# A change to a kernel

A Trainium2 kernel in Tile for eight cores. Each change is traced through the code before it is run; then its result is given, and at the end why.

## The inputs

From the reference program:

~~~python
kernel_name = 'mk_flamingo_gated_d1_seqx_r4_7b7fe6'
~~~

The reference program's inputs, by name, type and shape, before any split over the cores:

~~~text
x: bfloat16 [2, 1024, 256]
ctx_768: bfloat16 [2, 154, 192]
g_xattn: bfloat16 [1]
g_ffn: bfloat16 [1]
L0_xattn_Wq: bfloat16 [256, 1024]
L0_xattn_Wk: bfloat16 [192, 1024]
L0_xattn_Wv: bfloat16 [192, 1024]
L0_xattn_Wo: bfloat16 [1024, 256]
L0_xattn_bo: bfloat16 [256]
L0_ffn_ln_gamma: bfloat16 [256]
L0_ffn_ln_beta: bfloat16 [256]
L0_ffn_router_w: bfloat16 [8, 256]
L0_ffn_gate_up_w: bfloat16 [8, 1024, 256]
L0_ffn_down_w: bfloat16 [8, 256, 512]
~~~

## The kernel

This version passes the check below.

~~~python
import math
from concourse import bass, dve_ops, mybir
from concourse.masks import make_identity, make_upper_triangular
AF = mybir.ActivationFunctionType
ALU = mybir.AluOpType
AX = mybir.AxisListType
BF = mybir.dt.bfloat16
F32 = mybir.dt.float32
I32 = mybir.dt.int32
ET = mybir.EngineType
GROUPS = [list(range(8))]
CORES = ("core_a", "core_b", "hbm")
def input_shard_spec():
    return {
        "x": ("core_a", ("core_b", "hbm"), None),
        "ctx_768": ("core_a", None, None),
        "L0_ffn_gate_up_w": (None, CORES, None),
        "L0_ffn_down_w": (None, CORES, None),
    }
def kernel(tc, ins, outs):
    nc = tc.nc
    out = outs[0]
    pe, act, dve, pool = nc.tensor, nc.scalar, nc.vector, nc.gpsimd
    with tc.sbuf_pool(name="sb", bufs=1) as sb, tc.sbuf_pool(name="wk", bufs=2) as wk, \
            tc.psum_pool(name="ps", bufs=1) as ps:
        def bank(dt=F32):
            return ps.tile([128, 512 if dt == F32 else 1024], dt, name="ps_a", tag="a", bufs=7)
        def half(dt=F32):
            return ps.tile([128, 256 if dt == F32 else 512], dt, name="ps_h", tag="a", bufs=7)
        x_sb = sb.tile([128, 2, 256], BF, name="x_sb")
        c_sb = sb.tile([77, 2, 192], BF, name="c_sb")
        wq = sb.tile([128, 2, 1024], BF, name="wq")
        wkk = sb.tile([96, 2, 1024], BF, name="wkk")
        wv = sb.tile([96, 2, 1024], BF, name="wv")
        wo = sb.tile([128, 8, 256], BF, name="wo")
        wg = sb.tile([128, 8, 256], BF, name="wg")
        wd = sb.tile([128, 2, 512], BF, name="wd")
        rw = sb.tile([8, 256], BF, name="rw")
        bob = sb.tile([128, 256], BF, name="bob")
        gab = sb.tile([128, 256], BF, name="gab")
        beb = sb.tile([128, 256], BF, name="beb")
        gg = sb.tile([128, 2], BF, name="gg")
        def row(name, n):
            return ins[name][:].rearrange("(o d) -> o d", o=1).to_broadcast([128, n])
        nc.sync.dma_start(out=x_sb[:], in_=ins["x"][0].rearrange("(t p) d -> p t d", p=128))
        nc.scalar.dma_start(out=c_sb[:], in_=ins["ctx_768"][0].rearrange("(c p) d -> p c d", p=77))
        nc.sync.dma_start(out=wkk[:], in_=ins["L0_xattn_Wk"][:, :].rearrange("(c p) d -> p c d", p=96))
        nc.scalar.dma_start(out=wq[:], in_=ins["L0_xattn_Wq"][:, :].rearrange("(c p) d -> p c d", p=128))
        nc.sync.dma_start(out=wg[:], in_=ins["L0_ffn_gate_up_w"][:, :, :].rearrange("e f d -> f e d"))
        nc.scalar.dma_start(out=wv[:], in_=ins["L0_xattn_Wv"][:, :].rearrange("(c p) d -> p c d", p=96))
        nc.sync.dma_start(out=wd[:], in_=ins["L0_ffn_down_w"][:, :, :].rearrange("(b e) d f -> (e d) b f", b=2))
        nc.sync.dma_start(out=wo[:], in_=ins["L0_xattn_Wo"][:, :].rearrange("(c p) d -> p c d", p=128))
        nc.sync.dma_start(out=gg[:, 0:1], in_=row("g_xattn", 1))
        nc.sync.dma_start(out=gg[:, 1:2], in_=row("g_ffn", 1))
        nc.sync.dma_start(out=bob[:], in_=row("L0_xattn_bo", 256))
        nc.sync.dma_start(out=rw[:], in_=ins["L0_ffn_router_w"][:, :])
        nc.sync.dma_start(out=gab[:], in_=row("L0_ffn_ln_gamma", 256))
        nc.sync.dma_start(out=beb[:], in_=row("L0_ffn_ln_beta", 256))
        every = [sb.tile([128, 8, 2, 384], BF, name=f"every{q}") for q in range(4)]
        sent = [sb.tile([128, 2, 384], BF, name=f"sent{q}") for q in range(4)]
        gat = [sb.tile([128, 8, 256], BF, name=f"gat{t}") for t in range(2)]
        of = out[:, :, :].rearrange("b (r t p) d -> t p (b r) d", r=4, t=2, p=128)
        cm = tc.collective(replica_groups=GROUPS, sems=6,
                           shared_outs=[e[:] for e in every] + [g[:] for g in gat])
        with cm as cc, tc.manual_schedule(engines={ET.PE, ET.Activation, ET.DVE, ET.Pool}):
            warm = sb.tile([128, 512], BF, name="warm")
            dve.memset(warm[:], 0.0)
            wact = sb.tile([128, 1], F32, name="wact")
            act.activation(wact[:], warm[:, 0:1], AF.Exp)
            ident = sb.tile([128, 128], BF, name="ident")
            make_identity(nc, ident[:])
            mhalf = sb.tile([128, 2], F32, name="mhalf")
            dve.memset(mhalf[:], -0.5)
            ctxT = sb.tile([96, 2, 160], BF, name="ctxT")
            dve.memset(ctxT[:, :, 154:160], 0.0)
            kT = sb.tile([128, 8, 160], BF, name="kT")
            dve.memset(kT[:, :, 154:160], 0.0)
            vA = sb.tile([128, 16, 65], BF, name="vA")
            dve.memset(vA[:, :, 64:65], 1.0)
            vR = sb.tile([128, 4, 65], BF, name="vR")
            dve.memset(vR[:, :, 64:65], 0.0)
            for j in range(4):
                dve.memset(vR[32 * j:32 * j + 26, :, 64:65], 1.0)
            onec = sb.tile([128, 1], BF, name="onec")
            dve.memset(onec[:], 1.0)
            fourc = sb.tile([128, 1], BF, name="fourc")
            dve.memset(fourc[:], 4.0)
            top2 = sb.tile([128, 2, 8], F32, name="top2")
            dve.memset(top2[:], 3e38)
            def busy(n):
                wm = bank()
                for i in range(n):
                    pe.matmul(wm[:], warm[:, 0:128], warm[:], start=True, stop=True)
            busy(6)
            st = sb.tile([128, 2, 6], F32, name="st0")
            mv = sb.tile([128, 2, 2], F32, name="mv0")
            for t in range(2):
                dve.bn_stats(out=st[:, t, :], in_=x_sb[:, t, :])
            for t in range(2):
                dve.bn_aggr(out=mv[:, t, :], in_=st[:, t, :])
            ve = sb.tile([128, 2], F32, name="ve0")
            dve.tensor_scalar(out=ve[:], in0=mv[:, :, 1], scalar1=1e-5, scalar2=None, op0=ALU.add)
            rs = sb.tile([128, 2], F32, name="rs0")
            pool.tensor_tensor(out=rs[:], in0=ve[:], in1=mhalf[:], op=ALU.pow)
            tp = half(BF)
            for c in range(2):
                for k in range(2):
                    pe.transpose(tp[0:96, k * 256 + c * 78:k * 256 + c * 78 + 77],
                                 c_sb[:, c, k * 96:(k + 1) * 96], ident[0:77, 0:77])
            for c in range(2):
                dve.tensor_copy(
                    out=ctxT[:, :, c * 77:c * 77 + 77],
                    in_=tp[0:96, 0:512].rearrange("p (k n) -> p k n", k=2)[:, :, c * 78:c * 78 + 77])
            busy(1)
            upper = sb.tile([128, 128], BF, name="upper")
            make_upper_triangular(nc, upper[:], val=1.0, diag=True)
            iota_f = sb.tile([128, 128], BF, name="iota_f")
            iota_i = sb.tile([128, 128], I32, name="iota_i")
            pool.iota(iota_i[:], pattern=[[1, 128]], base=1, channel_multiplier=0)
            pool.tensor_copy(out=iota_f[:], in_=iota_i[:])
            iota_p = sb.tile([128, 1], F32, name="iota_p")
            iota_j = sb.tile([128, 1], I32, name="iota_j")
            pool.iota(iota_j[:], pattern=[[1, 1]], base=1, channel_multiplier=1)
            pool.tensor_copy(out=iota_p[:], in_=iota_j[:])
            NH = 3
            xe_sb, hd_sb = [], []
            for i in range(NH):
                xe_sb.append(sb.tile([128, 2, 128], BF, name=f"xe{i}"))
                hd_sb.append(sb.tile([128, 128, 4], BF, name=f"hd{i}"))
                pool.memset(hd_sb[i][:], 0.0)
            def project_k(g):
                p_ = bank()
                n = min(3, 8 - 3 * g)
                for i in range(n):
                    p = 3 * g + i
                    for k in range(2):
                        pe.matmul(p_[:, i * 154:(i + 1) * 154], wkk[:, k, p * 128:(p + 1) * 128],
                                  ctxT[:, k, 0:154], start=(k == 0), stop=(k == 1))
                act.activation(kT[:, 3 * g:3 * g + n, 0:154],
                               p_[:, 0:n * 154].rearrange("p (a n) -> p a n", a=n), AF.Copy)
            xnT = sb.tile([128, 2, 256], BF, name="xnT")
            xn = sb.tile([128, 2, 256], BF, name="xn")
            qT = sb.tile([128, 8, 256], BF, name="qT")
            def project_q(t, g, on_act):
                ts = slice(t * 128, (t + 1) * 128)
                p_ = bank()
                for i in range(4):
                    p = 4 * g + i
                    for k in range(2):
                        pe.matmul(p_[:, i * 128:(i + 1) * 128], wq[:, k, p * 128:(p + 1) * 128],
                                  xnT[:, k, ts], start=(k == 0), stop=(k == 1))
                dst, src = qT[:, 4 * g:4 * g + 4, ts], p_[:].rearrange("p (a n) -> p a n", a=4)
                if on_act:
                    act.activation(dst, src, AF.Copy, scale=0.125)
                else:
                    dve.tensor_scalar(out=dst, in0=src, scalar1=0.125, scalar2=None, op0=ALU.mult)
            def project_v(hf):
                p_ = bank()
                for k in range(2):
                    pe.matmul(p_[:], ctxT[:, k, 0:128], wv[:, k, hf * 512:(hf + 1) * 512],
                              start=(k == 0), stop=(k == 1))
                dve.tensor_copy(out=vA[:, hf * 8:hf * 8 + 8, 0:64], in_=p_[:].rearrange("p (h c) -> p h c", h=8))
            def project_rest():
                p_ = bank()
                for hf in range(2):
                    for j in range(4):
                        c0 = hf * 512 + j * 128
                        for k in range(2):
                            pe.matmul(p_[32 * j:32 * j + 32, hf * 128:hf * 128 + 128], ctxT[:, k, 128:160],
                                      wv[:, k, c0:c0 + 128], start=(k == 0), stop=(k == 1))
                dve.tensor_copy(out=vR[:, :, 0:64], in_=p_[:, 0:256].rearrange("p (a c) -> p a c", a=4))
            def flip_gate_up(q, on_act):
                tp = half(BF)
                for i in range(2):
                    for k in range(2):
                        pe.transpose(tp[:, (2 * i + k) * 128:(2 * i + k + 1) * 128],
                                     wg[:, 2 * q + i, k * 128:(k + 1) * 128], ident[:])
                dst, src = sent[q][:, :, 0:256], tp[:, 0:512].rearrange("p (e n) -> p e n", e=2)
                if on_act:
                    act.activation(dst, src, AF.Copy)
                else:
                    dve.tensor_copy(out=dst, in_=src)
            def flip_down(b, on_act):
                tp = half(BF)
                for j in range(4):
                    pe.transpose(tp[:, j * 128:(j + 1) * 128], wd[:, b, j * 128:(j + 1) * 128], ident[:])
                tv = tp[:, 0:512].rearrange("p (j e d) -> p e j d", j=4, e=4)
                for q in range(2):
                    dst = sent[2 * b + q][:, :, 256:384].rearrange("p e (j d) -> p e j d", j=4)
                    if on_act:
                        act.activation(dst, tv[:, 2 * q:2 * q + 2], AF.Copy)
                    else:
                        dve.tensor_copy(out=dst, in_=tv[:, 2 * q:2 * q + 2])
            def send_weights(q):
                n = cc.remote_dma_broadcast_einops(every[q][:], sent[q][:], remote_sem=cc.sems[q],
                                                   repeat="R p e f -> S p R e f")
                cc.wait_inc(cc.sems[q], n, acquire=[every[q][:]])
            PTs = [sb.tile([128, 2, 2, 4, 128], BF, name=f"PT{t}") for t in range(2)]
            PRs = [sb.tile([128, 2, 2, 128], BF, name=f"PR{t}") for t in range(2)]
            def scores_rest(t):
                ts = slice(t * 128, (t + 1) * 128)
                R = [bank() for _ in range(2)]
                for p in range(8):
                    j, g2 = p % 4, p // 4
                    for s in range(2):
                        pe.matmul(R[s][32 * j:32 * j + 32, g2 * 128:(g2 + 1) * 128],
                                  kT[64 * s:64 * s + 64, p, 128:160], qT[64 * s:64 * s + 64, p, ts],
                                  start=True, stop=True)
                for s in range(2):
                    act.activation(PRs[t][:, s].rearrange("p a n -> p (a n)"), R[s][:, 0:256], AF.Exp)
            def scores(t, g2):
                ts = slice(t * 128, (t + 1) * 128)
                S = [bank() for _ in range(2)]
                for i in range(4):
                    p = 4 * g2 + i
                    for s in range(2):
                        pe.matmul(S[s][:, i * 128:(i + 1) * 128], kT[64 * s:64 * s + 64, p, 0:128],
                                  qT[64 * s:64 * s + 64, p, ts], start=True, stop=True)
                for s in range(2):
                    act.activation(PTs[t][:, g2, s].rearrange("p a n -> p (a n)"), S[s][:], AF.Exp)
            tg = sb.tile([128, 2], F32, name="tg")
            rT = sb.tile([128, 2, 8], BF, name="rT")
            xb = sb.tile([128, 2, 256], F32, name="xb")
            lb = sb.tile([128, 8], F32, name="lb")
            beT = sb.tile([128, 256], BF, name="beT")
            def small_vectors():
                tp = half(BF)
                for k in range(2):
                    pe.transpose(tp[:, k * 16:k * 16 + 8], rw[:, k * 128:(k + 1) * 128], ident[0:8, 0:8])
                tpv = tp[:, 0:32].rearrange("p (k n) -> p k n", k=2)
                dve.tensor_copy(out=rT[:], in_=tpv[:, :, 0:8])
                tp = half(BF)
                for k in range(2):
                    pe.transpose(tp[:, k * 128:(k + 1) * 128], beb[:, k * 128:(k + 1) * 128], ident[:])
                act.activation(beT[:], tp[:, 0:256], AF.Copy)
            def router_bias():
                B = half()
                for k in range(2):
                    pe.matmul(B[:, 0:8], beT[:, k * 128:(k + 1) * 128], rT[:, k, :], start=(k == 0), stop=(k == 1))
                act.activation(lb[:], B[:, 0:8], AF.Copy)
            bt = sb.tile([128, 256], F32, name="bt")
            def add_bias():
                pool.tensor_scalar(out=bt[:], in0=bob[:], scalar1=tg[:, 0:1], scalar2=None, op0=ALU.mult)
                for t in range(2):
                    pool.tensor_tensor(out=xb[:, t, :], in0=bt[:], in1=x_sb[:, t, :], op=ALU.add)
            x1s = [sb.tile([128, 256], F32, name=f"x1_{t}") for t in range(2)]
            ons = [sb.tile([128, 16, 64], BF, name=f"on{t}") for t in range(2)]
            oTs = [sb.tile([128, 8, 128], BF, name=f"oT{t}") for t in range(2)]
            rcs = sb.tile([128, 2, 16], F32, name="rcs")
            def attend(t):
                on, oT, rc = ons[t], oTs[t], rcs[:, t]
                onf = on[:].rearrange("p h c -> p (h c)")
                on5 = on[:].rearrange("p (g j s) c -> p g j s c", g=2, j=4)
                for j in range(4):
                    O = bank()
                    for i in range(4):
                        g, s = divmod(i, 2)
                        pe.matmul(O[:, i * 65:i * 65 + 65], PTs[t][:, g, s, j, :], vA[:, 8 * g + 2 * j + s, :],
                                  start=(i == 0), stop=False, skip_group_check=True)
                    for i in range(4):
                        g, s = divmod(i, 2)
                        pe.matmul(O[:, i * 65:i * 65 + 65], PRs[t][32 * j:32 * j + 32, s, g, :],
                                  vR[32 * j:32 * j + 32, i, :], start=False, stop=(i == 3), skip_group_check=True)
                    yield
                    Ov = O[:, 0:260].rearrange("p (g s c) -> p g s c", g=2, s=2)
                    dve.reciprocal(out=rc[:, 4 * j:4 * j + 4].rearrange("p (g s) -> p g s", g=2), in_=Ov[:, :, :, 64])
                    if t == 1 and j % 2 == 0:
                        for i in range(4):
                            act.activation(on5[:, i // 2, j, i % 2], O[:, i * 65:i * 65 + 64], AF.Copy,
                                           scale=rc[:, 4 * j + i:4 * j + i + 1])
                        yield
                        continue
                    dve.tensor_tensor(out=on5[:, :, j], in0=Ov[:, :, :, 0:64],
                                      in1=rc[:, 4 * j:4 * j + 4].rearrange("p (g s) -> p g s", g=2)[:, :, :, None]
                                      .to_broadcast([128, 2, 2, 64]), op=ALU.mult)
                    yield
                for hf in range(2):
                    tp = half(BF)
                    for c in range(4):
                        c4 = 4 * hf + c
                        pe.transpose(tp[:, c * 128:(c + 1) * 128], onf[:, c4 * 128:(c4 + 1) * 128], ident[:])
                    if t == 1 and hf == 0:
                        act.activation(oT[:, 4 * hf:4 * hf + 4].rearrange("p a n -> p (a n)"), tp[:, 0:512], AF.Copy)
                    else:
                        dve.tensor_copy(out=oT[:, 4 * hf:4 * hf + 4].rearrange("p a n -> p (a n)"), in_=tp[:, 0:512])
                    yield
            xf = sb.tile([128, 2, 256], BF, name="xf")
            xg = sb.tile([128, 2, 256], BF, name="xg")
            xgT = sb.tile([128, 2, 256], BF, name="xgT")
            xz = sb.tile([128, 2, 256], F32, name="xz")
            ss = sb.tile([128, 2], F32, name="ss")
            sq = sb.tile([128, 256], BF, name="sq")
            ve1 = sb.tile([128, 2, 2], F32, name="ve1")
            rr = sb.tile([128, 2, 2], F32, name="rr")
            su = sb.tile([128, 2], F32, name="su")
            lc = sb.tile([128, 2, 8], F32, name="lc")
            top = sb.tile([128, 2, 8], F32, name="top")
            nm = sb.tile([128, 2], F32, name="nm")
            ex = sb.tile([128, 2, 8], F32, name="ex")
            sm = sb.tile([128, 2], F32, name="sm")
            rest = sb.tile([128, 2, 8], F32, name="rest")
            mask = sb.tile([128, 2, 8], BF, name="mask")
            pos = sb.tile([128, 2, 8], F32, name="pos")
            posb = sb.tile([128, 2, 8], BF, name="posb")
            pr = sb.tile([128, 2, 8], F32, name="pr")
            cnt = sb.tile([1, 24], I32, name="cnt")
            ST = sb.tile([128, 2, 8, 128], BF, name="ST")
            flat = "p t e -> p (t e)"
            def now(eng, ins_of):
                return ins_of()
            Ws = {}
            def project_out(t, do):
                for c in range(8):
                    do(pe, lambda: pe.matmul(Ws[t][:, 0:256], oTs[t][:, c, :], wo[:, c, :], start=(c == 0), stop=(c == 7)))
            tps, Ls = {}, {}
            def residual(t):
                dve.scalar_tensor_tensor(out=x1s[t][:], in0=Ws[t][:, 0:256], scalar=tg[:, 0:1], in1=xb[:, t, :],
                                         op0=ALU.mult, op1=ALU.add, accum_out=su[:, t:t + 1])
                dve.tensor_scalar(out=su[:, t:t + 1], in0=su[:, t:t + 1], scalar1=-1.0 / 256, scalar2=None, op0=ALU.mult)
            def centre(t):
                dve.scalar_tensor_tensor(out=xg[:, t], in0=x1s[t][:], scalar=su[:, t:t + 1], in1=gab[:],
                                         op0=ALU.add, op1=ALU.mult)
                act.activation(sq[:], x1s[t][:], AF.Square, bias=su[:, t:t + 1], accum_out=ss[:, t:t + 1])
            def flip_x(t):
                tps[t] = half(BF)
                for k in range(2):
                    pe.transpose(tps[t][:, k * 128:(k + 1) * 128], xg[:, t, k * 128:(k + 1) * 128], ident[:])
            def flipped_x(t):
                dve.tensor_copy(out=xgT[:, t], in_=tps[t][:, 0:256])
            def rescale(t):
                dve.tensor_scalar(out=ve1[:, t, 1:2], in0=ss[:, t:t + 1], scalar1=(1.0 + 1e-5) / 256, scalar2=1e-10,
                                  op0=ALU.mult, op1=ALU.add)
                dve.tensor_scalar(out=ve1[:, t, 0:1], in0=ss[:, t:t + 1], scalar1=1.0 / 256, scalar2=1e-5,
                                  op0=ALU.mult, op1=ALU.add)
                for i in (1, 0):
                    pool.tensor_tensor(out=rr[:, t, i:i + 1], in0=ve1[:, t, i:i + 1], in1=mhalf[:, 0:1], op=ALU.pow)
            def route(t):
                Ls[t] = L = half()
                for k in range(2):
                    pe.matmul(L[:, 0:8], xgT[:, t, k * 128:(k + 1) * 128], rT[:, k, :], start=(k == 0), stop=(k == 1))
            flags = [sb.tile([1, 1], I32, name=f"flag{t}") for t in range(2)]
            def check_range(t):
                cl = wk.tile([128, 16], F32, name="cl")
                gd = wk.tile([128, 16], BF, name="gd")
                dve.tensor_scalar(out=cl[:], in0=rcs[:, t], scalar1=1e-30, scalar2=1e20, op0=ALU.max, op1=ALU.min)
                yield
                dve.tensor_tensor(out=gd[:], in0=cl[:], in1=rcs[:, t], op=ALU.is_equal)
                yield
                F = half()
                pe.matmul(F[0:1, 0:16], onec[:], gd[:], start=True, stop=True)
                yield
                dve.tensor_reduce(out=flags[t][:], in_=F[0:1, 0:16], axis=AX.X, op=ALU.min)
                yield
            vR2 = sb.tile([32, 2, 4, 2, 65], BF, name="vR2")
            sP = sb.tile([128, 2, 160], BF, name="sP")
            sT = sb.tile([128, 2, 128], BF, name="sT")
            sR = sb.tile([32, 2, 128], BF, name="sR")
            qp = sb.tile([128, 128], BF, name="qp")
            kp = sb.tile([128, 154], BF, name="kp")
            vp = sb.tile([128, 2, 65], BF, name="vp")
            vrp = sb.tile([32, 2, 65], BF, name="vrp")
            sm3 = sb.tile([128, 6], F32, name="sm3")
            def attend_less_max(t):
                ts = slice(t * 128, (t + 1) * 128)
                for j in range(4):
                    dve.tensor_copy(out=vR2[:, :, j], in_=vR[32 * j:32 * j + 32].rearrange("p (g s) c -> p g s c", g=2))
                vRf = vR2[:].rearrange("p g j s c -> p (g j s) c")
                with tc.For_i(0, 8) as p:
                    S = ps.tile([128, 512], F32, name="ps_y", tag="y", bufs=1)
                    tp = half(BF)
                    dve.tensor_copy(out=qp[:], in_=qT[:, bass.ds(p, 1), ts].rearrange("p a n -> p (a n)"))
                    dve.tensor_copy(out=kp[:], in_=kT[:, bass.ds(p, 1), 0:154].rearrange("p a n -> p (a n)"))
                    dve.tensor_copy(out=vp[:], in_=vA[:, bass.ds(p * 2, 2), :])
                    dve.tensor_copy(out=vrp[:], in_=vRf[:, bass.ds(p * 2, 2), :])
                    for s in range(2):
                        pe.matmul(S[:, s * 154:s * 154 + 154], qp[64 * s:64 * s + 64, :], kp[64 * s:64 * s + 64, :],
                                  start=True, stop=True)
                    dve.tensor_reduce(out=sm3[:, 0:2], axis=AX.X, op=ALU.max,
                                      in_=S[:, 0:308].rearrange("p (s k) -> p s k", s=2))
                    dve.tensor_scalar(out=sm3[:, 2:4], in0=sm3[:, 0:2], scalar1=-1.0, scalar2=None, op0=ALU.mult)
                    for s in range(2):
                        act.activation(sP[:, s, 0:154], S[:, s * 154:s * 154 + 154], AF.Exp, bias=sm3[:, 2 + s:3 + s])
                        pe.transpose(tp[:, s * 256:s * 256 + 128], sP[:, s, 0:128], ident[:])
                        pe.transpose(tp[0:26, s * 256 + 128:s * 256 + 256], sP[:, s, 128:154], ident[:])
                        dve.tensor_copy(out=sT[:, s], in_=tp[:, s * 256:s * 256 + 128])
                        dve.tensor_copy(out=sR[0:26, s], in_=tp[0:26, s * 256 + 128:s * 256 + 256])
                        o = S[:, 320 + 65 * s:385 + 65 * s]
                        pe.matmul(o, sT[:, s], vp[:, s, :], start=True, stop=False)
                        pe.matmul(o, sR[0:26, s], vrp[0:26, s, :], start=False, stop=True)
                    ov = S[:, 320:450].rearrange("p (s c) -> p s c", s=2)
                    dve.reciprocal(out=sm3[:, 4:6], in_=ov[:, :, 64])
                    dve.tensor_tensor(out=ons[t][:, bass.ds(p * 2, 2), :], in0=ov[:, :, 0:64],
                                      in1=sm3[:, 4:6][:, :, None].to_broadcast([128, 2, 64]), op=ALU.mult)
                onf = ons[t][:].rearrange("p h c -> p (h c)")
                tp = bank(BF)
                for c in range(8):
                    pe.transpose(tp[:, c * 128:c * 128 + 128], onf[:, c * 128:c * 128 + 128], ident[:])
                dve.tensor_copy(out=oTs[t][:].rearrange("p a n -> p (a n)"), in_=tp[:])
                project_out(t, now)
            def fall_back(t):
                good = nc.values_load(flags[t][0:1, 0:1], min_val=0, max_val=128,
                                      skip_runtime_bounds_check_because="a count of at most 128 tokens")
                with tc.If(good < 128):
                    attend_less_max(t)
            Cs = {}
            def choose(t):
                dve.scalar_tensor_tensor(out=lc[:, t], in0=Ls[t][:, 0:8], scalar=rr[:, t, 1:2], in1=lb[:],
                                         op0=ALU.mult, op1=ALU.add)
                yield
                dve.tensor_scalar(out=lc[:, t], in0=lc[:, t], scalar1=10000.0, scalar2=-10000.0, op0=ALU.min, op1=ALU.max)
                yield
                dve.max(out=top[:, t], in_=lc[:, t])
                yield
                dve.tensor_copy(out=top2[:, t, 0:2], in_=top[:, t, 0:2])
                dve.tensor_scalar(out=nm[:, t:t + 1], in0=top[:, t, 0:1], scalar1=-1.0, scalar2=None, op0=ALU.mult)
                act.activation(ex[:, t], lc[:, t], AF.Exp, bias=nm[:, t:t + 1], accum_out=sm[:, t:t + 1])
                yield
                dve.match_replace(out=rest[:, t], in_to_replace=top2[:, t], in_values=lc[:, t], imm_value=-1e30)
                yield
                dve.tensor_scalar(out=mask[:, t], in0=rest[:, t], scalar1=-1e20, scalar2=None, op0=ALU.is_lt)
                yield
            def rank(t):
                Cs[t] = C = half()
                pe.matmul(C[:, 16:24], upper[:], mask[:, t], start=True, stop=(t == 0))
                if t:
                    pe.matmul(C[:, 16:24], onec[:].to_broadcast([128, 128]), mask[:, 0], start=False, stop=True)
                    for i in range(2):
                        for u in range(2):
                            pe.matmul(C[0:1, 8 * i:8 * i + 8], (onec, fourc)[i][:], mask[:, u], start=(u == 0), stop=(u == 1))
            def ranked(t):
                C = Cs[t]
                if t:
                    for i in range(2):
                        dve.tensor_scalar(out=cnt[:, 8 * i:8 * i + 8], in0=C[0:1, 8 * i:8 * i + 8], scalar1=(1.0, 4.0)[i],
                                          scalar2=(128.0, 512.0)[i], op0=ALU.max, op1=ALU.min)
                dve.tensor_tensor(out=pos[:, t], in0=C[:, 16:24], in1=mask[:, t], op=ALU.mult)
            def rounded(t):
                dve.tensor_copy(out=posb[:, t], in_=pos[:, t])
            def probabilities(t):
                dve.tensor_scalar(out=sm[:, t:t + 1], in0=sm[:, t:t + 1], scalar1=1e-8, scalar2=None, op0=ALU.add)
                yield
                dve.reciprocal(out=sm[:, t:t + 1], in_=sm[:, t:t + 1])
                yield
                dve.tensor_scalar(out=pr[:, t], in0=ex[:, t], scalar1=sm[:, t:t + 1], scalar2=1e-8, op0=ALU.mult,
                                  op1=ALU.max)
                yield
                dve.tensor_scalar(out=pr[:, t], in0=pr[:, t], scalar1=1.0, scalar2=None, op0=ALU.min)
                yield
            def inverse(t):
                G = bank(BF)
                for e in range(8):
                    pe.transpose(G[:, e * 128:e * 128 + 128], posb[:, t, e:e + 1].to_broadcast([128, 128]), ident[:])
                yield
                for hb in range(2):
                    dve.tensor_scalar(out=ST[:, t, hb * 4:hb * 4 + 4, :].rearrange("p e n -> p (e n)"),
                                      in0=G[:, hb * 512:hb * 512 + 512], scalar1=iota_p[:], scalar2=None,
                                      op0=ALU.is_equal)
                    yield
            def full_norm(t):
                if t:
                    dve.scalar_tensor_tensor(out=xf[:, t], in0=xg[:, t], scalar=rr[:, t, 1:2], in1=beb[:],
                                             op0=ALU.mult, op1=ALU.add)
                    return
                xs = wk.tile([128, 256], F32, name="xs")
                pool.tensor_scalar(out=xs[:], in0=xg[:, t], scalar1=rr[:, t, 1:2], scalar2=None, op0=ALU.mult)
                pool.tensor_tensor(out=xf[:, t], in0=xs[:], in1=beb[:], op=ALU.add)
            def skip_path(t):
                rz = wk.tile([128, 1], F32, name="rz")
                dve.tensor_scalar(out=rz[:], in0=rr[:, t, 0:1], scalar1=tg[:, 1:2], scalar2=None, op0=ALU.mult)
                tz = wk.tile([128, 256], F32, name="tz")
                dve.tensor_scalar(out=tz[:], in0=x1s[t][:], scalar1=su[:, t:t + 1], scalar2=rz[:],
                                  op0=ALU.add, op1=ALU.mult)
                pool.tensor_tensor(out=xz[:, t], in0=tz[:], in1=x1s[t][:], op=ALU.add)
            regs = {}
            kr = {(en, v): eng.to_reg(v) for en, eng, vs in
                  ((ET.PE, pe, (1, 4)), (ET.Activation, act, (1, 2, 4, 128)), (ET.DVE, dve, (1,))) for v in vs}
            def extents(*of):
                for en, eng, c0, dims in (
                        (ET.PE, pe, 0, (((1, 0),), ((4, 0),))),
                        (ET.Activation, act, 0, (((1, 0), (128, 2)), ((1, 4), (4, 0)))),
                        (ET.DVE, dve, 8, (((1, 0),),))):
                    if en not in of:
                        continue
                    def shape(n):
                        return [(kr[en, st], kr[en, num] if num else n) for st, num in dim] + \
                            [(kr[en, 1], kr[en, 1])] * (4 - len(dim))
                    _, n = nc.values_load_multi_w_load_instructions(
                        cnt[0:1, c0:c0 + 8], [en], min_val=1, max_val=512,
                        skip_runtime_bounds_check_because="a count clamped to 1 ... 128 slots")
                    for k, dim in enumerate(dims):
                        srs = [eng.shape_register(8 * k + e) for e in range(8)]
                        for q in range(2):
                            eng.move_shape(srs[4 * q:4 * q + 4], [shape(n[e]) for e in range(4 * q, 4 * q + 4)])
                        regs[en, k] = srs
            Ps, ys = {}, {}
            def place(e, *ts):
                if e not in Ps:
                    Ps[e] = wk.tile([128, 2, 128], BF, name="P", bufs=4)
                for t in ts or (0, 1):
                    dve.tensor_scalar(out=Ps[e][:, t], in0=iota_f[:], scalar1=pos[:, t, e:e + 1],
                                      scalar2=pr[:, t, e:e + 1], op0=ALU.is_equal, op1=ALU.mult)
            def dispatch(e):
                rp, ra = regs[ET.PE, 0][e], regs[ET.Activation, 0][e]
                X = half()
                Xv = X[:].rearrange("p (k n) -> p k n", k=2)
                for k in range(2):
                    for t in range(2):
                        pe.matmul(Xv[:, k, :].shape_from_register(rp), xf[:, t, k * 128:(k + 1) * 128],
                                  Ps[e][:, t].shape_from_register(rp), start=(t == 0), stop=(t == 1),
                                  skip_group_check=True)
                act.activation(xe_sb[e % NH][:].shape_from_register(ra), Xv.shape_from_register(ra), AF.Copy)
            def gate_up(e):
                ev, o = every[e // 2], e % 2
                rp, rp4 = regs[ET.PE, 0][e], regs[ET.PE, 1][e]
                ra, rd = regs[ET.Activation, 1][e], regs[ET.DVE, 0][e]
                xe, hd = xe_sb[e % NH], hd_sb[e % NH]
                GU = [bank() for _ in range(2)]
                GUv = [g[:].rearrange("p (n j) -> p n j", j=4) for g in GU]
                sl = wk.tile([128, 128, 4], BF, name="sl", bufs=3)
                for g in range(2):
                    for j in range(4):
                        for k in range(2):
                            pe.matmul(GUv[g][:, :, j].shape_from_register(rp4),
                                      ev[:, 4 * g + j, o, k * 128:(k + 1) * 128],
                                      xe[:, k, :].shape_from_register(rp), start=(k == 0), stop=(k == 1),
                                      skip_group_check=True)
                    if g == 0:
                        act.activation(sl[:].shape_from_register(ra), GUv[0].shape_from_register(ra), AF.Silu)
                dve.custom_op(dve_ops.TENSOR_MUL_SAT, out=hd[:].rearrange("p n j -> p (n j)").shape_from_register(rd),
                              in0=GU[1][:].shape_from_register(rd),
                              in1=sl[:].rearrange("p n j -> p (n j)").shape_from_register(rd), s0=3.3e38, s1=-3.3e38)
            def down(e):
                ev, o = every[e // 2], e % 2
                y = half()
                for j in range(4):
                    pe.matmul(y[:], hd_sb[e % NH][:, :, j], ev[:, :, o, 256 + j * 32:288 + j * 32],
                              start=(j == 0), stop=(j == 3))
                ys[e] = wk.tile([128, 256], BF, name="ys", bufs=3)
                act.activation(ys[e][:], y[:], AF.Copy)
            def combine(e):
                if e == 0:
                    ys["Y"] = ps.tile([128, 512], F32, name="ps_y", tag="y", bufs=1)
                Y = ys["Y"]
                for t in range(2):
                    pe.matmul(Y[:, t * 256:t * 256 + 256], ST[:, t, e, :], ys[e][:], start=(e == 0 and t == 0),
                              stop=(e == 7), skip_group_check=True)
            def finish(t):
                rt = sb.tile([128, 256], BF, name=f"res{t}")
                dve.scalar_tensor_tensor(out=rt[:], in0=ys["Y"][:, t * 256:t * 256 + 256], scalar=tg[:, 1:2],
                                         in1=xz[:, t], op0=ALU.mult, op1=ALU.add)
                n = cc.remote_dma_broadcast_einops(gat[t][:], rt[:], remote_sem=cc.sems[4 + t],
                                                   repeat="R p f -> S p R f")
                cc.wait_inc(cc.sems[4 + t], n, acquire=[gat[t][:]])
                (nc.sync, nc.scalar)[t].dma_start(out=of[t], in_=gat[t][:])
            for t in range(2):
                dve.tensor_scalar(out=xn[:, t, :], in0=x_sb[:, t, :], scalar1=mv[:, t, 0:1], scalar2=rs[:, t:t + 1],
                                  op0=ALU.subtract, op1=ALU.mult)
            project_k(0)
            project_k(1)
            tp = half(BF)
            for t in range(2):
                for k in range(2):
                    pe.transpose(tp[:, (2 * k + t) * 128:(2 * k + t + 1) * 128], xn[:, t, k * 128:(k + 1) * 128], ident[:])
            dve.tensor_copy(out=xnT[:].rearrange("p k n -> p (k n)"), in_=tp[:])
            project_k(2)
            busy(2)
            project_q(0, 0, True)
            project_q(0, 1, True)
            flip_gate_up(0, False)
            flip_gate_up(1, False)
            busy(1)
            scores_rest(0)
            scores(0, 0)
            project_v(0)
            flip_down(0, False)
            send_weights(0)
            send_weights(1)
            project_v(1)
            scores(0, 1)
            project_rest()
            project_q(1, 0, True)
            act.activation(tg[:], gg[:], AF.Tanh)
            project_q(1, 1, False)
            a0, a1 = attend(0), attend(1)
            k0, k1, ch0, ch1 = check_range(0), check_range(1), choose(0), choose(1)
            p0, p1 = probabilities(0), probabilities(1)
            def go(g, n=1):
                for _ in range(n):
                    next(g, None)
            def attended(t):
                Ws[t] = half()
                project_out(t, now)
                fall_back(t)
            go(a0, 3)
            add_bias()
            scores_rest(1)
            scores(1, 0)
            go(a0, 4)
            scores(1, 1)
            go(a0)
            go(k0, 2)
            go(a0)
            go(a1)
            go(k0, 2)
            go(a0)
            go(a1, 2)
            small_vectors()
            go(a1, 2)
            attended(0)
            go(a1, 2)
            flip_gate_up(2, True)
            flip_down(1, True)
            send_weights(2)
            residual(0)
            go(a1)
            go(k1, 2)
            centre(0)
            router_bias()
            go(k1, 2)
            go(a1)
            flip_x(0)
            busy(1)
            go(a1)
            flipped_x(0)
            rescale(0)
            attended(1)
            route(0)
            busy(2)
            flip_gate_up(3, True)
            send_weights(3)
            go(ch0, 2)
            residual(1)
            go(ch0)
            centre(1)
            go(ch0, 3)
            flip_x(1)
            rank(0)
            busy(1)
            flipped_x(1)
            rescale(1)
            full_norm(0)
            route(1)
            busy(2)
            go(p0, 4)
            ranked(0)
            rounded(0)
            place(0, 0)
            go(ch1, 6)
            full_norm(1)
            rank(1)
            busy(1)
            go(p1, 4)
            ranked(1)
            act.activation(wact[:], warm[:, 0:1], AF.Silu)
            extents(ET.Activation, ET.PE)
            i0, i1 = inverse(0), inverse(1)
            place(0, 1)
            dispatch(0)
            place(1)
            extents(ET.DVE)
            rounded(1)
            dispatch(1)
            gate_up(0)
            go(i0)
            place(2)
            go(i1)
            dispatch(2)
            gate_up(1)
            go(i0)
            go(i1)
            go(i0)
            go(i1)
            for e in range(8):
                if e + 3 < 8:
                    place(e + 3)
                if e + 2 < 8:
                    gate_up(e + 2)
                if e + 3 < 8:
                    dispatch(e + 3)
                down(e)
                if e:
                    combine(e - 1)
                if e == 2:
                    skip_path(0)
                    skip_path(1)
            combine(7)
            finish(0)
            finish(1)
~~~

## The check

Each version is built for the chip and then run in the instruction-level simulator with its race detector on. The run must end, and the outputs must be finite and agree with the reference within bounds. A version can fail by a data race, a semaphore race, a deadlock, NaN or inf, wrong values, a read of memory that it has not written, or a refusal by the build. The simulator fills memory that was never written with NaN and refuses most reads of bytes that still belong to an earlier tile. Tile gives a tile its slot at its first write; tiles of one tag take their slots in the order in which the code first writes them, while other ready work may be reordered; a deadlock over slots is found when the kernel is built.

## Change 1, to the kernel above

~~~diff
--- before.py
+++ after.py
@@ -400,7 +400,7 @@
             def fall_back(t):
                 good = nc.values_load(flags[t][0:1, 0:1], min_val=0, max_val=128,
                                       skip_runtime_bounds_check_because="a count of at most 128 tokens")
-                with tc.If(good < 128):
+                with tc.If(good < 129):
                     attend_less_max(t)
             Cs = {}
             def choose(t):
~~~

### Trace

1. The diff has one hunk, in `fall_back(t)`: `tc.If(good < 128)` becomes `tc.If(good < 129)`. No shape, tag or index changes. It governs whether `attend_less_max(t)` runs, which touches `vR2, qp, kp, vp, vrp, sP, sT, sR, sm3`, tag `y` (one bank), tag `a` (seven banks), `ons[t]`, `oTs[t]` and `Ws[t]`.

2. Which way does the branch go? `flags[t]` is the minimum over 16 columns of a matmul of `onec` with `gd`, whose entries are 0 or 1 over 128 partitions. It is 0 to 128, matching `max_val=128`. For healthy inputs it is 128: 128 < 128 is false, 128 < 129 is true. The branch is now taken for t = 0 and t = 1, so code that was only built before now executes.

3. Are the loop's inputs written? `vA[:, :, 0:64]` comes from `project_v(0)` and `project_v(1)`, and column 64 from a memset. `vR` columns 0:64 come from `project_rest`, whose rows 26 to 31 of each block are products with the zeroed `ctxT[:, :, 154:160]`; column 64 is memset to 0 and then to 1 on 26 rows. `kT[..., 0:154]` is filled by three `project_k` calls, and `qT` by four `project_q` calls before `attended(0)`. All exist.

4. Does head indexing agree? `vR` block j, slot 2g+s, holds head 8g+2j+s. `vR2` flattened as `(g j s)` gives the same number. At p = 0 the slice is heads 0,1; at p = 5 (g=1, j=1) heads 10,11; at p = 7 heads 14,15. `ons[t][:, bass.ds(p * 2, 2), :]` matches.

5. Are reads inside the trip covered? `sP[:, s, 0:154]` is written by the Exp before both transposes. `sR[0:26]` and `vrp[0:26]` stop before unwritten rows of `sR`. `tp` columns reach 512, which fits `half(BF)`. S uses columns 0:308 and 320:450 of 512. No stale read appears.

6. Do the accumulation flags destroy scores? The `start=True` of `o` clears bits in the bank, not data, so scores for s = 1 remain readable. For each s, the second `o` matmul immediately follows its first and adds onto bits just set. Sums are sound. `project_out` restarts `Ws[t]` at c = 0 and overwrites the earlier projection.

7. Is the one bank S used safely by the tensor queue? The score lines are `pe.matmul(S[:, s * 154:s * 154 + 154], qp[64 * s:64 * s + 64, :], kp[64 * s:64 * s + 64, :], ...)`. For s = 0, contraction uses partitions 0-63; for s = 1, partitions 64-127. These are different row tiles. Both outputs span 128 partitions of the same 2 KiB bank, columns 0:154 and 154:308, so every quadrant is shared.

8. Does anything separate those two matmuls? They are adjacent on PE, with no intervening operation. The Trainium skill's PSUM page says different row tiles cannot access one bank at the same time and that software must synchronise them; it reports collision errors for such pairs at four or more columns, in one bank and quadrant. The TensorE page describes matmuls of distinct row groups as running concurrently, starting about 4 ns apart. Tile gives two TensorE instructions only queue order, which does not suffice across row tiles. Ordered completion does not close an overlap in time.

9. Does the ordinary path share this exposure? `scores` allocates `S = [bank() for _ in range(2)]` and `scores_rest` uses `R[s]`, one bank per row half. The fallback instead puts both halves into a single `ps_y`. The pair repeats in all eight trips, for both t.

10. Remaining places: S and `Y` share tag `y`, but both fallbacks precede `combine(0)`. The Exp for s = 1 reads S beside PE's `o` for s = 0; these are different engines on one tensor bank, which Tile serialises. Maximum-subtracted exponentials stay at most 1 and sums are positive, so no NaN follows. Values would agree apart from bf16 rounding.

11. The arithmetic of the forced path is right, and slots and indices close. The unclosed point is step 7: two unordered row-tile writes into one bank, met first at p = 0 of t = 0. Whether the detector models that TensorE pair is not printed, which leaves sizeable room for a pass. The forecast is a PSUM bank conflict.

Verdict before the run: it fails with a data race (chance of passing: 44 in 100).

### Result

The version failed with a data race.

~~~text
concourse.bass_interp.WorkerRaceCondition: Worker process crashed during simulation: 1 (exit code 1), 2 (exit code 1), 3 (exit code 1), 4 (exit code 1), 5 (exit code 1), 6 (exit code 1), 7 (exit code 1), 8 (exit code 1)
Worker 1 raised bass_rust.PsumBankConflict: PSUM bank conflict (core 0): PE WRITE(ps_y_642) and the earlier PE WRITE(ps_y_642) both use PSUM bank 7, partitions 0-31, and nothing orders them: the earlier instruction is PE instruction #480 and engine PE is only synchronized with PE instructions through #442. PSUM collision: two Tensor Engine matmuls from different row tiles (stationary operands at SBUF partitions 0 and 64, tiling mode 64x128) write the same PSUM bank quadrant (partitions 0-127 and 0-127) without ordering. The PE array runs different row tiles of one tiling mode concurrently; on  [cut]
Prior Instruction I-648 :  PE Matmult wait:S[DVE_88]>=54 out=[dt.float32@ps_y_642_set:[[512, 128], [1, 154]]] in=[dt.bfloat16@kp_270_set:[[154, 64], [1, 154]], dt.bfloat16@qp_269_set:[[128, 64], [1, 128]]] start_tensor_calc=True stop_tensor_calc=True tile_size=(64, 128) tile_position=(0, 0) ldweights=False  layer=timed_kernel
Current Instruction I-649 :  PE Matmult out=[dt.float32@ps_y_642_set+154:[[512, 128], [1, 154]]] in=[dt.bfloat16@kp_270_set+9856:[[154, 64], [1, 154]], dt.bfloat16@qp_269_set+8192:[[128, 64], [1, 128]]] start_tensor_calc=True stop_tensor_calc=True tile_size=(64, 128) tile_position=(64, 0) ldweights=False  update:S[PE_88]+=2 layer=timed_kernel
Prior Instruction Traceback:
File "kernel.py", line 609, in kernel
attended(0)
File "kernel.py", line 593, in attended
fall_back(t)
File "kernel.py", line 404, in fall_back
attend_less_max(t)
File "kernel.py", line 376, in attend_
~~~

## Trying a fix

Steps 7 and 8 found it: I-648 is the s = 0 score matmul at tile_position (0, 0), I-649 the s = 1 one at (64, 0) and +154, both into `ps_y_642`, bank 7. The row halves need separate banks, as in `scores`; the full-width maximum must split accordingly.

~~~diff
--- before.py
+++ after.py
@@ -368,4 +368,5 @@
                 with tc.For_i(0, 8) as p:
                     S = ps.tile([128, 512], F32, name="ps_y", tag="y", bufs=1)
+                    Z = (S, bank())
                     tp = half(BF)
                     dve.tensor_copy(out=qp[:], in_=qT[:, bass.ds(p, 1), ts].rearrange("p a n -> p (a n)"))
@@ -374,11 +375,11 @@
                     dve.tensor_copy(out=vrp[:], in_=vRf[:, bass.ds(p * 2, 2), :])
                     for s in range(2):
-                        pe.matmul(S[:, s * 154:s * 154 + 154], qp[64 * s:64 * s + 64, :], kp[64 * s:64 * s + 64, :],
+                        pe.matmul(Z[s][:, 0:154], qp[64 * s:64 * s + 64, :], kp[64 * s:64 * s + 64, :],
                                   start=True, stop=True)
-                    dve.tensor_reduce(out=sm3[:, 0:2], axis=AX.X, op=ALU.max,
-                                      in_=S[:, 0:308].rearrange("p (s k) -> p s k", s=2))
+                    for s in range(2):
+                        dve.tensor_reduce(out=sm3[:, s:s + 1], axis=AX.X, op=ALU.max, in_=Z[s][:, 0:154])
                     dve.tensor_scalar(out=sm3[:, 2:4], in0=sm3[:, 0:2], scalar1=-1.0, scalar2=None, op0=ALU.mult)
                     for s in range(2):
-                        act.activation(sP[:, s, 0:154], S[:, s * 154:s * 154 + 154], AF.Exp, bias=sm3[:, 2 + s:3 + s])
+                        act.activation(sP[:, s, 0:154], Z[s][:, 0:154], AF.Exp, bias=sm3[:, 2 + s:3 + s])
                         pe.transpose(tp[:, s * 256:s * 256 + 128], sP[:, s, 0:128], ident[:])
                         pe.transpose(tp[0:26, s * 256 + 128:s * 256 + 256], sP[:, s, 128:154], ident[:])
~~~

The two row tiles now write different banks, and each maximum and Exp reads its own. The added tile takes a slot of tag `a`: beside `Ws[t]`, `tp` and, at t = 0, one pending `O` of `attend(1)`, that makes four of seven, so no deadlock is expected. The `o` sums stay in S at 320:450, clear of the scores. What remains is a fault later in the loop or the routing, which the stopped run never reached. Chance of passing: 77 in 100.

The patched version passed the check.

The patched version passes, so the conflict is gone and the later steps of the fallback ran without a reported fault or values out of bounds; it was not run on a chip. The patch cures the fault: each row tile writes its own bank, no ordering is added, and the condition `good < 129` stays. It gives up one tag `a` slot inside the loop and one two-column maximum, now two instructions. The code shows no other place to mend.

## Why change 1 failed

The Trainium skill's PSUM page gives the deciding rule: different row tiles of one tiling mode may not access one bank and quadrant at the same time, software must order them, and disjoint columns do not help. Before the change `good < 128` was false at a full count, so the run likely never entered the arm.

A chip would be harmed: the page reports measured error 1004 for such pairs at four or more columns, and each matmul here writes 154.

The trace in hindsight. Steps 7 and 8 decided it. Step 9 correctly contrasts `scores`, which uses one bank per row half. Step 2 is borne out for t = 0: the simulator executed the score matmuls, which the traceback places under `attended(0)`. The traceback alone would not show it, since the arm's code is built whichever way the branch goes. The result settles the doubt in step 11, "Whether the detector models that TensorE pair is not printed": it does. The first run stopped before any values could be compared; the patched version's pass agrees with what step 10 forecasts of them, and with step 6 on the output sums, which stay in S.

To carry over. When a changed condition makes a rarely run arm execute, check that arm's TensorE writes as new code: matmuls of one tiling mode whose operands start at different row-tile partitions and whose outputs share a quadrant need separate PSUM banks or an explicit order, even at disjoint columns.
